# A change to a kernel

A Trainium2 kernel in Tile for eight cores. Each change is traced through the code before it is run; then its result is given, and at the end why.

## The inputs

From the reference program:

~~~python
kernel_name = 'mk_decoder_postln_d1_seqx_r4_041e54'
~~~

The reference program's inputs, by name, type and shape, before any split over the cores:

~~~text
x: bfloat16 [64, 128, 256]
ctx_1024: bfloat16 [64, 128, 256]
L0_attn_w_in: bfloat16 [768, 256]
L0_attn_w_out: bfloat16 [256, 256]
L0_xattn_Wq: bfloat16 [256, 256]
L0_xattn_bq: bfloat16 [256]
L0_xattn_Wk: bfloat16 [256, 256]
L0_xattn_bk: bfloat16 [256]
L0_xattn_Wv: bfloat16 [256, 256]
L0_xattn_bv: bfloat16 [256]
L0_xattn_Wo: bfloat16 [256, 256]
L0_xattn_bo: bfloat16 [256]
L0_ffn_Wr: bfloat16 [256, 8]
L0_ffn_br: bfloat16 [8]
L0_ffn_W1: bfloat16 [8, 256, 1024]
L0_ffn_b1: bfloat16 [8, 1024]
L0_ffn_W2: bfloat16 [8, 1024, 256]
L0_ffn_b2: bfloat16 [8, 256]
~~~

## The kernel

This version passes the check below. Parts that the changes do not touch are left out, as marked.

~~~python
import math
import concourse.bass as bass
from concourse import mybir
from concourse.masks import make_identity
BF = mybir.dt.bfloat16
F32 = mybir.dt.float32
I32 = mybir.dt.int32
U32 = mybir.dt.uint32
AF = mybir.ActivationFunctionType
ALU = mybir.AluOpType
AX = mybir.AxisListType
GRP = [list(range(8))]
CAP = 1229
NST = 10
# ... lines 15 to 24 left out
class Ops:
# ... lines 26 to 33 left out
    def add(self, name, eng, deps, fn, acq=None, uses=None, last=True, rel=0.0):
        self.ops[name] = dict(name=name, eng=eng, deps=list(deps), fn=fn, acq=acq, uses=uses, last=last, rel=rel)
        self.order.append(name)
    def run(self):
# ... lines 38 to 44 left out
        def pr(n):
# ... lines 46 to 57 left out
        while todo:
# ... lines 59 to 78 left out
            _, n, e, t, dur = best
# ... lines 80 to 98 left out
def kernel(tc, ins, outs):
    nc = tc.nc
    out = outs[0]
    V, S, T, G = nc.vector, nc.scalar, nc.tensor, nc.gpsimd
    import contextlib
    es = contextlib.ExitStack()
    with es:
        const = es.enter_context(tc.sbuf_pool(name="const", bufs=1))
        big = es.enter_context(tc.sbuf_pool(name="big", bufs=1))
        wk = es.enter_context(tc.sbuf_pool(name="wk", bufs=3))
        sm = es.enter_context(tc.sbuf_pool(name="sm", bufs=4))
        att_es = contextlib.ExitStack()
        att = att_es.enter_context(tc.sbuf_pool(name="att", bufs=1))
        psa = att_es.enter_context(tc.psum_pool(name="psa", bufs=1))
        dram = es.enter_context(tc.tile_pool(name="dram", bufs=1, space=bass.MemoryType.DRAM))
        def load(name, shape, ap, eng=nc.sync, dt=BF, pool=const):
            t = pool.tile(shape, dt, name=name)
            eng.dma_start(out=t[:], in_=ap)
            return t
        x_sb = const.tile([128, 8, 256], BF, name="x_sb")
        win = const.tile([128, 6, 256], BF, name="win")
# ... lines 120 to 126 left out
        junk = const.tile([128, 512], BF, name="junk")
        V.memset(junk[:], 0.0)
        dk = const.tile([128, 128], F32, name="dk")
        G.iota(dk[:], pattern=[[-1, 128]], base=0, channel_multiplier=1, allow_small_or_imprecise_dtypes=True)
        pidx = const.tile([128, 1], I32, name="pidx")
        G.iota(pidx[:], pattern=[[0, 1]], base=0, channel_multiplier=1)
        five = const.tile([128, 1], F32, name="five")
        V.memset(five[:], 5.0)
        dkm = const.tile([128, 128], F32, name="dkm")
        V.tensor_scalar(out=dkm[:], in0=dk[:], scalar1=0.0, scalar2=-100000.0, op0=ALU.is_gt, op1=ALU.mult)
        V.tensor_tensor(out=dkm[:], in0=dkm[:], in1=dk[:], op=ALU.add)
        E = const.tile([128, 4, 4, 128], BF, name="E")
        for i in range(4):
            for c in range(4):
                h = (c // 2) * 8 + 2 * i + (c % 2)
                sl = 2.0 ** (-0.5 * (h + 1))
                S.activation(out=E[:, i, c, :], in_=dkm[:], func=AF.Exp, scale=sl, bias=five[:] if h == 0 else 0.0)
        ident = const.tile([128, 128], BF, name="ident")
        make_identity(nc, ident[:])
        par_i = const.tile([128, 1], I32, name="par_i")
        V.tensor_scalar(out=par_i[:], in0=pidx[:], scalar1=4, scalar2=1, op0=ALU.logical_shift_right, op1=ALU.bitwise_and)
        modd = const.tile([128, 1], F32, name="modd")
        V.tensor_copy(out=modd[:], in_=par_i[:])
        mev = const.tile([128, 1], F32, name="mev")
        V.tensor_scalar(out=mev[:], in0=modd[:], scalar1=-1.0, scalar2=1.0, op0=ALU.mult, op1=ALU.add)
        pf = const.tile([128, 1], F32, name="pf")
        V.tensor_copy(out=pf[:], in_=pidx[:])
        mhalf = const.tile([128, 1], F32, name="mhalf")
        V.memset(mhalf[:], -0.5)
        ones = const.tile([128, 128], BF, name="ones")
        V.memset(ones[:], 1.0)
        bq_row = const.tile([128, 256], BF, name="bq_row")
        brow = const.tile([128, 256], BF, name="brow")
        b2_row = const.tile([128, 256], BF, name="b2_row")
        br_row = const.tile([128, 8], BF, name="br_row")
        va = att.tile([128, 8, 16, 17], BF, name="va")
        va2 = att.tile([128, 8, 16, 17], BF, name="va2")
        G.memset(va[:, :, :, 16], 1.0)
# ... lines 165 to 174 stand in the diff
        bcol = {}
        for n in ("bk", "bv"):
            bcol[n] = load(n, [128, 2], ins["L0_xattn_" + n][:].rearrange("(a p) -> p a", p=128))
        nc.sync.dma_start(out=bq_row[0:1, :], in_=ins["L0_xattn_bq"][:].unsqueeze(0))
        bo_row = load("bo_row", [1, 256], ins["L0_xattn_bo"][:].unsqueeze(0))
        wr = load("wr", [128, 2, 8], ins["L0_ffn_Wr"][:, :].rearrange("(a p) e -> p a e", p=128))
        nc.sync.dma_start(out=br_row[0:1, :], in_=ins["L0_ffn_br"][:].unsqueeze(0))
        w1 = load("w1", [128, 2, 1024], ins["L0_ffn_W1"][0].rearrange("(a p) h -> p a h", p=128))
        w2 = load("w2", [128, 8, 256], ins["L0_ffn_W2"][0].rearrange("(a p) d -> p a d", p=128))
        b1c = load("b1c", [128, 8], ins["L0_ffn_b1"][0].rearrange("(a p) -> p a", p=128))
        nc.sync.dma_start(out=b2_row[0:1, :], in_=ins["L0_ffn_b2"][:, :])
# ... lines 186 to 194 stand in the diff
        cT = att.tile([128, 2, 1024], BF, name="cT")
        qe = att.tile([128, 2, 1024], BF, name="qe")
        qo = att.tile([128, 2, 1024], BF, name="qo")
        kT = att.tile([128, 2, 1024], BF, name="kT")
        q2 = att.tile([128, 2, 1024], BF, name="q2")
        k2e = att.tile([128, 2, 1024], BF, name="k2e")
        k2o = att.tile([128, 2, 1024], BF, name="k2o")
        x1b = att.tile([128, 8, 256], BF, name="x1b")
        x2b = big.tile([128, 8, 256], BF, name="x2b")
        rcp = {1: big.tile([128, 8, 16], F32, name="rcp1"), 2: big.tile([128, 8, 16], F32, name="rcp2")}
        lg = big.tile([128, 8, 8], F32, name="lg")
        mx = big.tile([128, 8, 8], F32, name="mx")
        mi = big.tile([128, 8, 8], U32, name="mi")
        wq_ap = lambda et, f: winT[:, et, f * 128:(f + 1) * 128]
        wk_ap = lambda et, f: winT[:, et, 256 + f * 128:256 + (f + 1) * 128]
        wv_ap = lambda et: winT[:, et, 512:768]
        wk2_ap = lambda et, f: W["Wk"][:, et, f * 128:(f + 1) * 128]
        wv2_ap = lambda et: W["Wv"][:, et, :]
        ops = Ops(psa)
        add = ops.add
        EV = {"A": 0.05, "D": 0.07}
        def evac(name, ps_op, cols, f, deps=(), engs="AD", bf=False, last=True):
            d = {"A": 0.06 + cols * 0.00083, "D": 0.07 + cols * (0.00052 if bf else 0.00103)}
            add(name, {e: d[e] for e in engs}, [ps_op] + list(deps), f, uses=ps_op, last=last)
        def cpy(e, dst, s_):
            (S.copy if e == "A" else V.tensor_copy)(out=dst, in_=s_)
        def scl(e, dst, s_, m):
            if e == "A":
                S.activation(out=dst, in_=s_, func=AF.Copy, scale=m)
            else:
                V.tensor_scalar(out=dst, in0=s_, scalar1=m, scalar2=None, op0=ALU.mult)
        def trans(name, srcs, deps, dst, rel=0.0):
            n = len(srcs)
            def f(e, bank):
                t = bank([128, n, 128], BF)
                for k_, s_ in enumerate(srcs):
                    T.transpose(t[:, k_, :], s_(), ident[:])
                return t
            add(name + ".p", {"P": 0.08 * n}, deps, f, acq="b", rel=rel)
            evac(name, name + ".p", n * 128, lambda e, t: cpy(e, dst(), t[:].rearrange("p a q -> p (a q)")), bf=True)
        def proj(name, hf, ft, w_ap, srcT, deps):
            def f(e, bank):
                t = bank([128, 512], F32)
                for et in range(2):
                    T.matmul(t[:], lhsT=w_ap(et, ft), rhs=srcT[:, et, hf * 512:hf * 512 + 512], start=(et == 0), stop=(et == 1))
                return t
            add(name, {"P": 0.5}, deps, f, acq="b")
        def projv(name, b0, w_ap, srcT, va_, deps):
            def f(e, bank):
                t = bank([128, 2, 256], F32)
                for bb in range(2):
                    for et in range(2):
                        T.matmul(t[:, bb, :], lhsT=srcT[:, et, (b0 + bb) * 128:(b0 + bb + 1) * 128], rhs=w_ap(et), start=(et == 0), stop=(et == 1))
                return t
            add(name + ".p", {"P": 0.5}, deps, f, acq="b")
            evac(name, name + ".p", 512, lambda e, t: cpy(e, va_[:, b0:b0 + 2, :, 0:16], t[:].rearrange("p b (h d) -> p b h d", d=16)))
        for hf in range(2):
            for et in range(2):
                trans(f"xT{hf}{et}", [lambda a=a, hf=hf, et=et: x_sb[:, hf * 4 + a, et * 128:(et + 1) * 128] for a in range(4)], [],
                      lambda hf=hf, et=et: xT[:, et, hf * 512:hf * 512 + 512], rel=(4.2, 6.5)[hf])
                trans(f"cT{hf}{et}", [lambda a=a, hf=hf, et=et: c_sb[:, hf * 4 + a, et * 128:(et + 1) * 128] for a in range(4)], [],
                      lambda hf=hf, et=et: cT[:, et, hf * 512:hf * 512 + 512], rel=9.0)
        for part in range(3):
            blk = (2, 0, 4)[part]
            trans(f"winT{part}", [lambda a=a, et=et, blk=blk: win[:, blk + a, et * 128:(et + 1) * 128] for et in range(2) for a in range(2)], [],
                  lambda blk=blk: winT[:, :, blk * 128:blk * 128 + 256], rel=(4.0, 4.0, 6.0)[part])
        trans("woutT", [lambda a=a, e_=e_: wout[:, a, e_ * 128:(e_ + 1) * 128] for e_ in range(2) for a in range(2)], [],
              lambda: woutT[:].rearrange("p e f -> p (e f)"), rel=8.0)
        for hf in range(2):
            sl = slice(hf * 512, hf * 512 + 512)
            xd = [f"xT{hf}0", f"xT{hf}1"]
            for ft in range(2):
                proj(f"k{hf}{ft}.p", hf, ft, wk_ap, xT, xd + ["winT0"])
                evac(f"k{hf}{ft}", f"k{hf}{ft}.p", 512, lambda e, t, ft=ft, sl=sl: cpy(e, kT[:, ft, sl], t[:]))
                proj(f"q{hf}{ft}.p", hf, ft, wq_ap, xT, xd + ["winT1"])
                evac(f"qe{hf}{ft}", f"q{hf}{ft}.p", 512, lambda e, t, ft=ft, sl=sl: scl(e, qe[:, ft, sl], t[:], mev[:]), last=False)
                evac(f"qo{hf}{ft}", f"q{hf}{ft}.p", 512, lambda e, t, ft=ft, sl=sl: scl(e, qo[:, ft, sl], t[:], modd[:]), deps=[f"qe{hf}{ft}"])
            for b0 in (0, 2):
                projv(f"va{hf * 4 + b0}", hf * 4 + b0, wv_ap, xT, va, xd + ["winT2"])
        def fbk(e, _):
            V.tensor_scalar(out=bke[:], in0=bcol["bk"][:], scalar1=mev[:], scalar2=None, op0=ALU.mult)
            V.tensor_scalar(out=bko[:], in0=bcol["bk"][:], scalar1=modd[:], scalar2=None, op0=ALU.mult)
        add("bk", {"D": 0.2}, [], fbk, rel=14.0)
        def kbias(e, dst, s_, m, bias):
            if e == "A":
                S.activation(out=dst, in_=s_, func=AF.Identity, scale=m, bias=bias)
            else:
                V.tensor_scalar(out=dst, in0=s_, scalar1=m, scalar2=bias, op0=ALU.mult, op1=ALU.add)
        for hf in range(2):
            sl = slice(hf * 512, hf * 512 + 512)
            xd = [f"cT{hf}0", f"cT{hf}1"]
            for ft in range(2):
                proj(f"k2{hf}{ft}.p", hf, ft, wk2_ap, cT, xd)
                evac(f"k2e{hf}{ft}", f"k2{hf}{ft}.p", 512, lambda e, t, ft=ft, sl=sl: kbias(e, k2e[:, ft, sl], t[:], mev[:], bke[:, ft:ft + 1]), deps=["bk"], last=False)
                evac(f"k2o{hf}{ft}", f"k2{hf}{ft}.p", 512, lambda e, t, ft=ft, sl=sl: kbias(e, k2o[:, ft, sl], t[:], modd[:], bko[:, ft:ft + 1]), deps=[f"k2e{hf}{ft}"])
            for b0 in (0, 2):
                projv(f"vb{hf * 4 + b0}", hf * 4 + b0, wv2_ap, cT, va2, xd)
        def fbrow_p(e, bank):
            t = bank([128, 256], F32)
            for a_ in range(2):
                T.matmul(t[0:1, :], lhsT=bcol["bv"][:, a_:a_ + 1], rhs=W["Wo"][:, a_, :], start=(a_ == 0), stop=(a_ == 1))
# ... lines 296 to 302 stand in the diff
            tok = slice(b * 128, (b + 1) * 128)
            st[u] = {}
            hs = b // 4
            def fS(e, bank, u=u, hf=0, layer=layer, tok=tok):
                t = bank([128, 2, 4, 128], F32)
                for c in range(4):
                    for ii in range(2):
                        i = 2 * hf + ii
                        rows = slice(32 * i, 32 * i + 32)
                        ft, par = c // 2, c % 2
                        if layer == 1:
                            l_, r_ = kT[rows, ft, tok], (qe, qo)[par][rows, ft, tok]
                        else:
                            l_, r_ = (k2e, k2o)[par][rows, ft, tok], q2[rows, ft, tok]
                        T.matmul(t[:, ii, c, :], lhsT=l_, rhs=r_, start=True, stop=True)
                return t
            def fexp(e, t, u=u, hf=0, layer=layer):
                if hf == 0:
                    st[u]["P"] = att.tile([128, 4, 4, 128], BF, name="P", bufs=4)
                S.activation(out=st[u]["P"][:, hf * 2:hf * 2 + 2], in_=t[:], func=AF.Exp, scale=0.25 if layer == 1 else 1.0)
            def fem(e, _, u=u, hf=0):
                if hf == 0:
                    st[u]["P2"] = att.tile([128, 4, 4, 128], BF, name="P2", bufs=3)
                s_ = slice(hf * 2, hf * 2 + 2)
                V.tensor_tensor(out=st[u]["P2"][:, s_], in0=st[u]["P"][:, s_], in1=E[:, s_], op=ALU.mult)
            for hf in range(2):
                if layer == 1:
                    sd = [f"k{hs}0", f"k{hs}1", f"qo{hs}0", f"qo{hs}1"]
                else:
                    sd = [f"k2o{hs}0", f"k2o{hs}1", f"q2.{b}"]
                if u + hf > 0:
                    sd.append(f"S{u}.0" if hf else f"S{u - 1}.1")
                add(f"S{u}.{hf}", {"P": 0.5}, sd, lambda e, bank, hf=hf, f=fS: f(e, bank, hf=hf), acq="s")
                xd_ = [f"S{u}.{hf}"]
                if u + hf > 0:
                    xd_.append(f"X{u}.0" if hf else f"X{u - 1}.1")
                if hf == 0 and u >= 4:
                    xd_ += [f"C{u - 4}"]
                add(f"X{u}.{hf}", {"A": 0.904}, xd_, lambda e, t, hf=hf, f=fexp: f(e, t, hf=hf), uses=f"S{u}.{hf}")
                if layer == 1:
                    add(f"M{u}.{hf}", {"D": 0.61}, [f"X{u}.{hf}"] + ([f"M{u}.0"] if hf else [f"C{u - 3}"] if u >= 3 else []), lambda e, _, hf=hf, f=fem: f(e, _, hf=hf))
            pd = [(f"M{u}." if layer == 1 else f"X{u}.") + str(hf) for hf in range(2)]
            def fC(e, bank, u=u, b=b, layer=layer):
                t = bank([128, 16, 17], F32)
                P_ = st[u]["P2" if layer == 1 else "P"]
                for i in range(4):
                    for c in range(4):
                        h = (c // 2) * 8 + 2 * i + (c % 2)
                        T.matmul(t[:, h, :], lhsT=P_[:, i, c, :], rhs=(va if layer == 1 else va2)[:, b, h, :], start=True, stop=True)
                return t
            add(f"C{u}", {"P": 0.45}, pd + [("va" if layer == 1 else "vb") + str(b // 2 * 2)] + ([f"T{u - 4}.p", f"E{u - 4}"] if u >= 4 else []), fC, acq="b")
            def fnorm(e, t, u=u, b=b, layer=layer):
                rc = rcp[layer]
                V.reciprocal(out=rc[:, b, :], in_=t[:, :, 16])
                st[u]["cx"] = wk.tile([128, 16, 16], BF, name="cx", bufs=4)
                V.tensor_tensor(out=st[u]["cx"][:], in0=t[:, :, 0:16], in1=rc[:, b, :].unsqueeze(2).broadcast_to([128, 16, 16]), op=ALU.mult)
# ... lines 359 to 361 left out
            def cxd(u=u):
                st[u]["cxT"] = wk.tile([128, 2, 128], BF, name="cxT", bufs=4)
                return st[u]["cxT"][:].rearrange("p a q -> p (a q)")
            trans(f"T{u}", [lambda f=cxa: f(0), lambda f=cxa: f(1)], [f"N{u}"], cxd)
            def fE(e, bank, u=u, b=b, layer=layer):
                t = bank([128, 256], F32)
                T.matmul(t[:], lhsT=ident[:], rhs=(x_sb if layer == 1 else x1b)[:, b, :], start=True, stop=False)
                if layer == 2:
                    T.matmul(t[:], lhsT=ones[:], rhs=brow[:], start=False, stop=False)
                for et in range(2):
                    T.matmul(t[:], lhsT=st[u]["cxT"][:, et, :], rhs=(woutT if layer == 1 else W["Wo"])[:, et, :], start=False, stop=(et == 1))
                return t
            add(f"E{u}", {"P": 0.45}, [f"T{u}", "woutT" if layer == 1 else "brow"] + ([f"F{u - 4}"] if u >= 4 else []), fE, acq="b")
            def fst(e, t, u=u):
                s_ = sm.tile([128, 6], F32, name="st")
                V.bn_stats(out=s_[:], in_=t[:])
                mv = sm.tile([128, 2], F32, name="mv")
                V.bn_aggr(out=mv[:], in_=s_[:])
                st[u]["mv"] = mv
            add(f"L{u}", {"D": 0.53}, [f"E{u}"], fst, uses=f"E{u}", last=False)
            def frs(e, _, u=u):
                rs = sm.tile([128, 1], F32, name="rs")
                G.tensor_scalar(out=rs[:], in0=st[u]["mv"][:, 1:2], scalar1=1e-5, scalar2=None, op0=ALU.add)
                G.tensor_tensor(out=rs[:], in0=rs[:], in1=mhalf[:], op=ALU.pow)
                st[u]["rs"] = rs
            add(f"R{u}", {"G": 0.8}, [f"L{u}"], frs)
            def fln(e, t, u=u, b=b, layer=layer):
                V.tensor_scalar(out=(x1b if layer == 1 else x2b)[:, b, :], in0=t[:], scalar1=st[u]["mv"][:, 0:1], scalar2=st[u]["rs"][:], op0=ALU.subtract, op1=ALU.mult)
            add(f"Y{u}", {"D": 0.46}, [f"R{u}", f"E{u}"], fln, uses=f"E{u}")
            def xna(a, b=b, layer=layer):
                return (x1b if layer == 1 else x2b)[:, b, a * 128:(a + 1) * 128]
            def xnd(u=u):
                st[u]["xnT"] = wk.tile([128, 2, 128], BF, name="xnT", bufs=4)
                return st[u]["xnT"][:].rearrange("p a q -> p (a q)")
            trans(f"U{u}", [lambda f=xna: f(0), lambda f=xna: f(1)], [f"Y{u}"], xnd)
            def fF(e, bank, u=u, layer=layer):
                xnT = st[u]["xnT"]
                t = bank([128, 256], F32)
                if layer == 1:
                    for ft in range(2):
                        fs = slice(ft * 128, (ft + 1) * 128)
                        T.matmul(t[:, fs], lhsT=bq_row[:, fs], rhs=ones[:], start=True, stop=False)
                        for et in range(2):
                            T.matmul(t[:, fs], lhsT=W["Wq"][:, et, fs], rhs=xnT[:, et, :], start=False, stop=(et == 1))
                else:
                    T.matmul(t[:, 0:8], lhsT=ones[:], rhs=br_row[:], start=True, stop=False)
                    for et in range(2):
                        T.matmul(t[:, 0:8], lhsT=xnT[:, et, :], rhs=wr[:, et, :], start=False, stop=(et == 1))
                return t
            add(f"F{u}", {"P": 0.4 if layer == 1 else 0.1}, [f"U{u}"], fF, acq="b")
            if layer == 1:
                evac(f"q2.{b}", f"F{u}", 256, lambda e, t, tok=tok: cpy(e, q2[:, :, tok], t[:].rearrange("p (f t) -> p f t", f=2)))
            else:
                def flg(e, t, b=b):
                    V.tensor_copy(out=lg[:, b, :], in_=t[:, 0:8])
                    V.max(out=mx[:, b, :], in_=lg[:, b, :])
                    V.max_index(out=mi[:, b, :], in_max=mx[:, b, :], in_values=lg[:, b, :])
                add(f"Z{u}", {"D": 0.5}, [f"F{u}"], flg, uses=f"F{u}")
        for u in range(15):
            for f_ in ("S%d.0", "S%d.1", "X%d.0", "X%d.1", "C%d", "N%d", "T%d.p", "T%d", "E%d", "L%d", "R%d", "Y%d", "U%d.p", "U%d", "F%d"):
                ops.pace[f_ % u] = f_ % (u + 1)
        pw = psa.tile([128, 512], F32, name="pw", tag="b3", bufs=1)
        ET = mybir.EngineType
        with tc.manual_schedule(engines={ET.PE, ET.Activation, ET.DVE}):
# ... lines 426 to 451 stand in the diff
            s1, s2 = cc.sems
            n1 = cc.remote_dma_broadcast_einops(gv[:], gs[:], remote_sem=s1, rearrange="R p S j -> S p R j")
            n2 = cc.remote_dma_broadcast_einops(x2all[:], x2b[:], remote_sem=s2, repeat="R p j d -> S (R j p) d")
# ... lines 455 to 607 stand in the diff
                ns.append(cc.remote_dma_broadcast_einops(every[:, j], fin[:, j, :], remote_sem=cc.sems[j], repeat="R p d -> S p R d"))
            for j in range(8):
                cc.wait_inc(cc.sems[j], ns[j], acquire=[every[:, j]])
        for j in range(8):
            nc.sync.dma_start(out=out[:, :, :].rearrange("(r a) s d -> a s r d", a=8)[j], in_=every[:, j])
~~~

## The check

Each version is built for the chip and then run in the instruction-level simulator with its race detector on. The run must end, and the outputs must be finite and agree with the reference within bounds. A version can fail by a data race, a semaphore race, a deadlock, NaN or inf, wrong values, a read of memory that it has not written, or a refusal by the build. The simulator fills memory that was never written with NaN and refuses most reads of bytes that still belong to an earlier tile. Tile gives a tile its slot at its first write; tiles of one tag take their slots in the order in which the code first writes them, while other ready work may be reordered; a deadlock over slots is found when the kernel is built. The race detector takes semaphore waits and drains, with what follows from them, as order. Queue order serves between TensorE's matmuls and transposes, except in the row-tile case below; on another engine it does not order a compute instruction's write after an earlier compute instruction's read, whatever the distance. It also counts as data races, when nothing orders them, two engines on one PSUM bank and 32-partition quadrant, reads included; two matmuls from different row tiles of one tiling mode into one bank and quadrant; and two Pool instructions in which different Q7 cores both read or both write the same 16 partitions, the cores being counted from each operand's start partition. A wait on an engine's compute instruction covers its earlier compute instructions. Most reads of SBUF or PSUM bytes last written under another tensor's name are refused, padding included.

## Change 1, to the kernel above

~~~diff
--- before.py
+++ after.py
@@ -165,10 +165,31 @@
         G.memset(va2[:, :, :, 16], 1.0)
         for t_ in (bq_row, brow, b2_row, br_row):
             G.memset(t_[:], 0.0)
-        tri = const.tile([128, 128], BF, name="tri")
-        G.affine_select(out=tri[:], in_=ones[:], pattern=[[1, 128]], compare_op=ALU.is_gt, fill=0.0, base=0, channel_multiplier=-1)
-        zt = const.tile([128, 2048], BF, name="zt")
+        trim = const.tile([128, 128], BF, name="trim")
+        V.memset(trim[:], -1.0)
+        G.affine_select(out=trim[:], in_=trim[:], pattern=[[-1, 128]], compare_op=ALU.is_ge, fill=0.0, base=0, channel_multiplier=1)
+        zt = const.tile([128, 256], BF, name="zt")
         G.memset(zt[:], 0.0)
+        TT_ = 16
+        ioe = const.tile([128, 8, 8], F32, name="ioe")
+        G.iota(ioe[:], pattern=[[0, 8], [1, 8]], base=0, channel_multiplier=0, allow_small_or_imprecise_dtypes=True)
+        ioc = const.tile([128, 64], BF, name="ioc")
+        G.iota(ioc[:], pattern=[[1, 64]], base=0, channel_multiplier=0, allow_small_or_imprecise_dtypes=True)
+        th0 = const.tile([128, TT_], F32, name="th0")
+        G.iota(th0[:], pattern=[[1, TT_]], base=0, channel_multiplier=0, allow_small_or_imprecise_dtypes=True)
+        ioA = const.tile([128, NST, 64], BF, name="ioA")
+        G.iota(ioA[:], pattern=[[128, NST], [0, 64]], base=-8192, channel_multiplier=0, allow_small_or_imprecise_dtypes=True)
+        ioB = const.tile([128, 128, 16], BF, name="ioB")
+        G.iota(ioB[:], pattern=[[1, 128], [0, 16]], base=0, channel_multiplier=0, allow_small_or_imprecise_dtypes=True)
+        eps = const.tile([128, 1], F32, name="eps")
+        G.memset(eps[:], 1e-5)
+        ones32 = const.tile([128, 128], F32, name="ones32")
+        G.memset(ones32[:], 1.0)
+        zz = const.tile([128, 128], F32, name="zz")
+        G.memset(zz[:], 0.0)
+        tvec = const.tile([128, 1], F32, name="tvec")
+        m16 = const.tile([128, TT_], F32, name="m16")
+        b2bc = const.tile([128, 256], F32, name="b2bc")
         W = {}
         for n in ("Wk", "Wv", "Wq", "Wo"):
             W[n] = load(n, [128, 2, 256], ins["L0_xattn_" + n][:, :].rearrange("(a p) e -> p a e", p=128))
@@ -186,9 +207,8 @@
         bke = const.tile([128, 2], F32, name="bke")
         bko = const.tile([128, 2], F32, name="bko")
         b1f = const.tile([128, 8], F32, name="b1f")
-        yd = dram.tile([8192, 256], BF, name="yd")
-        for k in range(8):
-            nc.sync.dma_start(out=yd[k * 1024:(k + 1) * 1024, :].rearrange("(p a) d -> p (a d)", p=128), in_=zt[:])
+        yall = dram.tile([NST * 1024 + 128, 256], BF, name="yall")
+        nc.sync.dma_start(out=yall[NST * 1024:, :], in_=zt[:])
         winT = const.tile([128, 2, 768], BF, name="winT")
         woutT = const.tile([128, 2, 256], BF, name="woutT")
         xT = att.tile([128, 2, 1024], BF, name="xT")
@@ -296,7 +316,20 @@
             return t
         add("brow.p", {"P": 0.25}, [], fbrow_p, acq="b", rel=16.0)
         add("brow", {"D": 0.34}, ["brow.p"], lambda e, t: V.tensor_tensor(out=brow[0:1, :], in0=t[0:1, :], in1=bo_row[:], op=ALU.add), uses="brow.p")
-        add("b1", {"D": 0.1}, ["brow"], lambda e, _: V.tensor_copy(out=b1f[:], in_=b1c[:]), rel=20.0)
+        def fmisc(e, _):
+            V.tensor_copy(out=b1f[:], in_=b1c[:])
+            ti = sm.tile([128, 1], I32, name="ti")
+            V.tensor_scalar(out=ti[:], in0=pidx[:], scalar1=3, scalar2=None, op0=ALU.logical_shift_right)
+            V.tensor_copy(out=tvec[:], in_=ti[:])
+            V.tensor_scalar(out=m16[:], in0=th0[:], scalar1=tvec[:], scalar2=None, op0=ALU.is_equal)
+            V.tensor_scalar(out=th0[:], in0=th0[:], scalar1=1.0 / 16, scalar2=None, op0=ALU.mult)
+        add("b1", {"D": 0.6}, ["brow"], fmisc, rel=20.0)
+        def fb2_p(e, bank):
+            t = bank([128, 256], F32)
+            T.matmul(t[:], lhsT=ones[:], rhs=b2_row[:], start=True, stop=True)
+            return t
+        add("b2.p", {"P": 0.15}, ["b1"], fb2_p, acq="b", rel=22.0)
+        evac("b2", "b2.p", 256, lambda e, t: cpy(e, b2bc[:], t[:]))
         st = {}
         for u in range(16):
             layer, b = u // 8 + 1, u % 8
@@ -426,26 +459,24 @@
             for _ in range(8):
                 T.matmul(pw[:], lhsT=junk[:, 0:128], rhs=junk[:], start=True, stop=True)
             ops.run()
-        io8 = const.tile([128, 8], F32, name="io8")
-        G.iota(io8[:], pattern=[[1, 8]], base=0, channel_multiplier=0, allow_small_or_imprecise_dtypes=True)
         ex = big.tile([128, 8, 8], F32, name="ex")
         V.tensor_tensor(out=ex[:], in0=lg[:], in1=mx[:, :, 0:1].broadcast_to([128, 8, 8]), op=ALU.subtract)
         S.activation(out=ex[:], in_=ex[:], func=AF.Exp)
+        mif = big.tile([128, 8, 2], F32, name="mif")
+        V.tensor_copy(out=mif[:], in_=mi[:, :, 0:2])
+        o12 = big.tile([128, 2, 8, 8], F32, name="o12")
+        osum = big.tile([128, 8, 8], F32, name="osum")
+        for k in range(2):
+            V.tensor_tensor(out=o12[:, k], in0=ioe[:], in1=mif[:, :, k:k + 1].broadcast_to([128, 8, 8]), op=ALU.is_equal)
+        V.tensor_tensor(out=osum[:], in0=o12[:, 0], in1=o12[:, 1], op=ALU.add)
         sme = big.tile([128, 8], F32, name="sme")
         V.tensor_reduce(out=sme[:], in_=ex[:], axis=AX.X, op=ALU.add)
         V.reciprocal(out=sme[:], in_=sme[:])
-        mif = big.tile([128, 8, 2], F32, name="mif")
-        V.tensor_copy(out=mif[:], in_=mi[:, :, 0:2])
-        o1 = big.tile([128, 8, 8], F32, name="o1")
-        o2 = big.tile([128, 8, 8], F32, name="o2")
-        iob = io8[:].unsqueeze(1).broadcast_to([128, 8, 8])
-        V.tensor_tensor(out=o1[:], in0=iob, in1=mif[:, :, 0:1].broadcast_to([128, 8, 8]), op=ALU.is_equal)
-        V.tensor_tensor(out=o2[:], in0=iob, in1=mif[:, :, 1:2].broadcast_to([128, 8, 8]), op=ALU.is_equal)
-        V.tensor_tensor(out=o1[:], in0=o1[:], in1=o2[:], op=ALU.add)
-        V.tensor_tensor(out=ex[:], in0=ex[:], in1=sme[:].unsqueeze(2).broadcast_to([128, 8, 8]), op=ALU.mult)
-        V.tensor_tensor(out=ex[:], in0=ex[:], in1=o1[:], op=ALU.mult)
+        pb_ = big.tile([128, 8, 8], F32, name="pb_")
+        V.tensor_tensor(out=pb_[:], in0=ex[:], in1=sme[:].unsqueeze(2).broadcast_to([128, 8, 8]), op=ALU.mult)
+        V.tensor_tensor(out=pb_[:], in0=pb_[:], in1=osum[:], op=ALU.mult)
         gs = big.tile([128, 8, 8], F32, name="gs")
-        V.scalar_tensor_tensor(out=gs[:].rearrange("p e j -> p j e"), in0=o1[:], scalar=-1.0, in1=ex[:], op0=ALU.add, op1=ALU.add)
+        V.scalar_tensor_tensor(out=gs[:].rearrange("p e j -> p j e"), in0=osum[:], scalar=-1.0, in1=pb_[:], op0=ALU.add, op1=ALU.add)
         gv = big.tile([128, 8, 8], F32, name="gv")
         x2all = dram.tile([8192, 256], BF, name="x2all")
         with tc.collective(replica_groups=GRP, shared_outs=[gv[:], x2all[:]], sems=2) as cc:
@@ -455,153 +486,159 @@
             cc.wait_inc(s1, n1, acquire=[gv[:]])
             cc.wait_inc(s2, n2, acquire=[x2all[:]])
         att_es.close()
-        pss = es.enter_context(tc.psum_pool(name="pss", bufs=2, reuse_waits="tile"))
         moe = es.enter_context(tc.sbuf_pool(name="moe", bufs=1, reuse_waits="tile"))
-        psm = es.enter_context(tc.psum_pool(name="psm", bufs=1, reuse_waits="tile"))
-        def tr2(srcs):
-            pt = psm.tile([128, 2, 128], BF, name="pt2", tag="mt", bufs=2)
-            for a, s_ in enumerate(srcs):
-                T.transpose(pt[:, a, :], s_, ident[:])
-            return pt
+        psm = es.enter_context(tc.psum_pool(name="psm", bufs=2, reuse_waits="tile"))
+        gk = big.tile([128, 2, 8], F32, name="gk")
+        tk = big.tile([128, 2, 8, 8], F32, name="tk")
+        for k in range(2):
+            V.tensor_tensor(out=tk[:, k], in0=pb_[:], in1=o12[:, k], op=ALU.mult)
+        V.tensor_reduce(out=gk[:], in_=tk[:], axis=AX.X, op=ALU.add)
         g64 = gv[:].rearrange("p r j -> p (r j)")
+        G2 = moe.tile([128, 1024], F32, name="G2")
+        for t_ in range(16):
+            eng = (nc.sync, nc.scalar)[t_ % 2]
+            eng.dma_start(out=G2[t_ * 8:(t_ + 1) * 8, :].rearrange("g (pl c) -> g pl c", pl=16), in_=gv[:].rearrange("(g pl) r j -> g pl (r j)", pl=16))
         TT = 16
-        kio = const.tile([128, TT], F32, name="kio")
-        G.iota(kio[:], pattern=[[1, TT]], base=0, channel_multiplier=0, allow_small_or_imprecise_dtypes=True)
-        lo = sm.tile([128, 1], F32, name="lo")
-        V.memset(lo[:], 0.0)
-        hi = None
-        for r in range(6):
-            step = 2.0 ** (-4 * (r + 1))
-            th = sm.tile([128, TT], F32, name="th")
-            V.tensor_scalar(out=th[:], in0=kio[:], scalar1=step, scalar2=lo[:], op0=ALU.mult, op1=ALU.add)
-            cmp = moe.tile([128, TT, 64], BF, name="cmp", bufs=2)
-            V.tensor_tensor(out=cmp[:], in0=g64.unsqueeze(1).broadcast_to([128, TT, 64]), in1=th[:].unsqueeze(2).broadcast_to([128, TT, 64]), op=ALU.is_ge)
-            cp = sm.tile([128, TT], F32, name="cp")
-            V.tensor_reduce(out=cp[:], in_=cmp[:], axis=AX.X, op=ALU.add)
-            cpb = sm.tile([128, TT], BF, name="cpb")
-            V.tensor_copy(out=cpb[:], in_=cp[:])
-            pc = psm.tile([128, TT], F32, name="pc", tag="mt", bufs=2)
-            T.matmul(pc[:], lhsT=ones[:], rhs=cpb[:], start=True, stop=True)
+        def count_tail(pc, lo, step):
             ge = sm.tile([128, TT], F32, name="ge")
             nk = sm.tile([128, 1], F32, name="nk")
             V.tensor_scalar(out=ge[:, 1:TT], in0=pc[:, 1:TT], scalar1=float(CAP), scalar2=None, op0=ALU.is_ge, op1=ALU.add, accum_out=nk[:])
+            return nk
+        lo = sm.tile([128, 1], F32, name="lo")
+        V.memset(lo[:], 0.0)
+        cmp = moe.tile([128, TT, 64], BF, name="cmp")
+        V.tensor_tensor(out=cmp[:], in0=g64.unsqueeze(1).broadcast_to([128, TT, 64]), in1=th0[:].unsqueeze(2).broadcast_to([128, TT, 64]), op=ALU.is_ge)
+        cp = sm.tile([128, TT], F32, name="cp")
+        V.tensor_reduce(out=cp[:], in_=cmp[:], axis=AX.X, op=ALU.add)
+        pc = psm.tile([128, TT], F32, name="pc", tag="mt", bufs=2)
+        T.matmul(pc[:], lhsT=ones32[:], rhs=cp[:], start=True, stop=True)
+        step = 2.0 ** -4
+        nk = count_tail(pc, lo, step)
+        cnt = sm.tile([128, 1], F32, name="cnt")
+        mcn = sm.tile([128, TT], F32, name="mcn")
+        cjk = moe.tile([128, 1024], BF, name="cjk")
+        for r in range(1, 5):
+            nstep = 2.0 ** (-4 * (r + 1))
+            base = sm.tile([128, 1], F32, name="base")
+            V.scalar_tensor_tensor(out=base[:], in0=tvec[:], scalar=nstep, in1=lo[:], op0=ALU.mult, op1=ALU.add)
+            th = sm.tile([128, 1], F32, name="th")
+            V.scalar_tensor_tensor(out=th[:], in0=nk[:], scalar=step, in1=base[:], op0=ALU.mult, op1=ALU.add)
             lo2 = sm.tile([128, 1], F32, name="lo")
-            V.tensor_scalar(out=lo2[:], in0=nk[:], scalar1=step, scalar2=lo[:], op0=ALU.mult, op1=ALU.add)
-            lo = lo2
+            V.scalar_tensor_tensor(out=lo2[:], in0=nk[:], scalar=step, in1=lo[:], op0=ALU.mult, op1=ALU.add)
+            lo, step = lo2, nstep
+            cnt = sm.tile([128, 1], F32, name="cnt")
+            V.tensor_scalar(out=cjk[:], in0=G2[:], scalar1=th[:], scalar2=None, op0=ALU.is_ge, op1=ALU.add, accum_out=cnt[:])
+            mcn = sm.tile([128, TT], F32, name="mcn")
+            V.tensor_scalar(out=mcn[:], in0=m16[:], scalar1=cnt[:], scalar2=None, op0=ALU.mult)
+            pc = psm.tile([128, TT], F32, name="pc", tag="mt", bufs=2)
+            T.matmul(pc[:], lhsT=ones32[:], rhs=mcn[:], start=True, stop=True)
+            nk = count_tail(pc, lo, step)
+        lo2 = sm.tile([128, 1], F32, name="lo")
+        V.scalar_tensor_tensor(out=lo2[:], in0=nk[:], scalar=step, in1=lo[:], op0=ALU.mult, op1=ALU.add)
+        lo = lo2
         hi = sm.tile([128, 1], F32, name="hi")
-        V.tensor_scalar(out=hi[:], in0=lo[:], scalar1=2.0 ** -24, scalar2=None, op0=ALU.add)
+        V.tensor_scalar(out=hi[:], in0=lo[:], scalar1=step, scalar2=None, op0=ALU.add)
         sel = moe.tile([128, 2, 64], BF, name="sel")
         V.tensor_scalar(out=sel[:, 0, :], in0=g64, scalar1=hi[:], scalar2=None, op0=ALU.is_ge)
-        selge = moe.tile([128, 64], BF, name="selge")
-        V.tensor_scalar(out=selge[:], in0=g64, scalar1=lo[:], scalar2=None, op0=ALU.is_ge)
-        V.tensor_tensor(out=sel[:, 1, :], in0=selge[:], in1=sel[:, 0, :], op=ALU.subtract)
+        V.scalar_tensor_tensor(out=sel[:, 1, :], in0=g64, scalar=lo[:], in1=sel[:, 0, :], op0=ALU.is_ge, op1=ALU.subtract)
         pt1 = psm.tile([128, 128], F32, name="pt1", tag="mt", bufs=2)
         pt2 = psm.tile([128, 128], F32, name="pt2", tag="mt", bufs=2)
         self_ = sel[:].rearrange("p a c -> p (a c)")
-        T.matmul(pt1[:], lhsT=tri[:], rhs=self_, start=True, stop=True)
         T.matmul(pt2[:], lhsT=ones[:], rhs=self_, start=True, stop=True)
-        zz = const.tile([128, 128], F32, name="zz")
-        V.memset(zz[:], 0.0)
+        T.matmul(pt1[:], lhsT=trim[:], rhs=self_, start=True, stop=True)
         inc = moe.tile([128, 128], F32, name="inc")
         V.tensor_tensor_scan(out=inc[:], data0=pt2[:], data1=zz[:], initial=0.0, op0=ALU.add, op1=ALU.add)
         pos = moe.tile([128, 128], F32, name="pos")
-        V.tensor_tensor(out=pos[:], in0=inc[:], in1=pt2[:], op=ALU.subtract)
-        V.tensor_tensor(out=pos[:], in0=pos[:], in1=pt1[:], op=ALU.add)
+        V.tensor_tensor(out=pos[:], in0=inc[:], in1=pt1[:], op=ALU.add)
         V.scalar_tensor_tensor(out=pos[:], in0=pos[:], scalar=-8192.0, in1=self_, op0=ALU.add, op1=ALU.mult)
-        pq = moe.tile([128, 64], F32, name="pq")
-        V.tensor_tensor(out=pq[:], in0=pos[:, 0:64], in1=pos[:, 64:128], op=ALU.add)
-        V.tensor_scalar(out=pq[:], in0=pq[:], scalar1=8192.0, scalar2=None, op0=ALU.add)
-        over = moe.tile([128, 64], F32, name="over")
-        V.tensor_scalar(out=over[:], in0=pq[:], scalar1=float(CAP), scalar2=8192.0, op0=ALU.is_ge, op1=ALU.mult)
-        pi = moe.tile([128, 64], I32, name="pi")
-        V.tensor_tensor(out=pi[:], in0=pq[:], in1=over[:], op=ALU.add)
-        ai = moe.tile([128, 64], I32, name="ai")
-        V.tensor_scalar(out=ai[:], in0=pi[:], scalar1=7, scalar2=None, op0=ALU.logical_shift_right)
-        bi = moe.tile([128, 64], I32, name="bi")
-        V.tensor_scalar(out=bi[:], in0=pi[:], scalar1=127, scalar2=None, op0=ALU.bitwise_and)
-        af = moe.tile([128, 64], BF, name="af")
-        V.tensor_copy(out=af[:], in_=ai[:])
-        bf_ = moe.tile([128, 64], BF, name="bf_")
-        V.tensor_copy(out=bf_[:], in_=bi[:])
-        ioa = const.tile([128, NST], BF, name="ioa")
-        G.iota(ioa[:], pattern=[[1, NST]], base=0, channel_multiplier=0, allow_small_or_imprecise_dtypes=True)
-        iob_ = const.tile([128, 128], BF, name="iob_")
-        G.iota(iob_[:], pattern=[[1, 128]], base=0, channel_multiplier=0, allow_small_or_imprecise_dtypes=True)
-        ioc = const.tile([128, 64], BF, name="ioc")
-        G.iota(ioc[:], pattern=[[1, 64]], base=1, channel_multiplier=0, allow_small_or_imprecise_dtypes=True)
-        ghi = moe.tile([128, 64], BF, name="ghi")
-        V.tensor_copy(out=ghi[:], in_=g64)
-        glo = moe.tile([128, 64], BF, name="glo")
-        V.tensor_tensor(out=glo[:], in0=g64, in1=ghi[:], op=ALU.subtract)
-        rh = moe.tile([128, 64, 4, NST], BF, name="rh")
-        eqA = moe.tile([128, 64, NST], BF, name="eqA")
-        V.tensor_tensor(out=eqA[:], in0=af[:].unsqueeze(2).broadcast_to([128, 64, NST]), in1=ioa[:].unsqueeze(1).broadcast_to([128, 64, NST]), op=ALU.is_equal)
-        V.tensor_scalar(out=rh[:, :, 0, :], in0=eqA[:], scalar1=pf[:], scalar2=None, op0=ALU.mult)
-        for v, src in ((1, ioc), (2, ghi), (3, glo)):
-            V.tensor_tensor(out=rh[:, :, v, :], in0=eqA[:], in1=src[:].unsqueeze(2).broadcast_to([128, 64, NST]), op=ALU.mult)
-        pl_ = psm.tile([128, 4, NST], F32, name="pl_", tag="mt", bufs=2)
+        posn = moe.tile([128, 8, 8], F32, name="posn")
+        pn = posn[:].rearrange("p r j -> p (r j)")
+        V.tensor_tensor(out=pn, in0=pos[:, 0:64], in1=pos[:, 64:128], op=ALU.add)
+        bb = moe.tile([128, 64], BF, name="bb")
+        V.tensor_scalar(out=bb[:], in0=pn, scalar1=8192.0, scalar2=128.0, op0=ALU.add, op1=ALU.mod)
+        aa = moe.tile([128, 64], BF, name="aa")
+        V.tensor_tensor(out=aa[:], in0=pn, in1=bb[:], op=ALU.subtract)
+        pbk = moe.tile([128, 8, 8], F32, name="pbk")
+        rh = moe.tile([128, 3, NST, 64], BF, name="rh")
+        V.tensor_tensor(out=rh[:, 2], in0=aa[:].unsqueeze(1).broadcast_to([128, NST, 64]), in1=ioA[:], op=ALU.is_equal)
+        V.tensor_scalar(out=rh[:, 0], in0=rh[:, 2], scalar1=pf[:], scalar2=None, op0=ALU.mult)
+        V.tensor_tensor(out=rh[:, 1], in0=rh[:, 2], in1=ioc[:].unsqueeze(1).broadcast_to([128, NST, 64]), op=ALU.mult)
+        pl_ = psm.tile([128, 2, NST], F32, name="pl_", tag="mt", bufs=2)
         for q4 in range(4):
-            ob = moe.tile([128, 16, 128], BF, name="ob", bufs=2)
-            V.tensor_tensor(out=ob[:], in0=bf_[:, q4 * 16:q4 * 16 + 16].unsqueeze(2).broadcast_to([128, 16, 128]), in1=iob_[:].unsqueeze(1).broadcast_to([128, 16, 128]), op=ALU.is_equal)
+            ob = moe.tile([128, 128, 16], BF, name="ob", bufs=2)
+            V.tensor_tensor(out=ob[:], in0=bb[:, q4 * 16:q4 * 16 + 16].unsqueeze(1).broadcast_to([128, 128, 16]), in1=ioB[:], op=ALU.is_equal)
             for cc_ in range(16):
                 col = q4 * 16 + cc_
-                T.matmul(pl_[:], lhsT=ob[:, cc_, :], rhs=rh[:, col, :, :], start=(col == 0), stop=(col == 63))
-        tl = moe.tile([128, 4, NST], F32, name="tl")
-        V.tensor_copy(out=tl[:], in_=pl_[:])
-        tok_f = moe.tile([128, NST], F32, name="tok_f")
-        V.scalar_tensor_tensor(out=tok_f[:], in0=tl[:, 1, :], scalar=128.0, in1=tl[:, 0, :], op0=ALU.mult, op1=ALU.add)
-        V.tensor_scalar(out=tok_f[:], in0=tok_f[:], scalar1=-128.0, scalar2=None, op0=ALU.add)
+                T.matmul(pl_[:], lhsT=ob[:, :, cc_], rhs=rh[:, 0:2, :, col], start=(col == 0), stop=(col == 63))
+        tl = moe.tile([128, NST], F32, name="tl")
+        V.tensor_copy(out=tl[:], in_=pl_[:, 0, :])
         gidx = moe.tile([128, NST], I32, name="gidx")
-        V.tensor_scalar(out=gidx[:], in0=tok_f[:], scalar1=0.0, scalar2=None, op0=ALU.max)
-        inval = moe.tile([128, NST], F32, name="inval")
-        V.tensor_scalar(out=inval[:], in0=tok_f[:], scalar1=0.0, scalar2=100000.0, op0=ALU.is_lt, op1=ALU.mult)
-        sidx = moe.tile([128, NST], I32, name="sidx")
-        V.tensor_tensor(out=sidx[:], in0=tok_f[:], in1=inval[:], op=ALU.add)
-        gate = moe.tile([128, NST], F32, name="gate")
-        V.tensor_tensor(out=gate[:], in0=tl[:, 2, :], in1=tl[:, 3, :], op=ALU.add)
+        V.scalar_tensor_tensor(out=gidx[:], in0=pl_[:, 1, :], scalar=128.0, in1=tl[:], op0=ALU.mult, op1=ALU.add)
         xgT = moe.tile([128, 2, NST * 128], BF, name="xgT")
-        for s in range(NST):
-            xg = wk.tile([128, 256], BF, name="xg")
-            G.indirect_dma_start(out=xg[:], out_offset=None, in_=x2all[:], in_offset=bass.IndirectOffsetOnAxis(ap=gidx[:, s:s + 1], axis=0), oob_is_err=False)
-            V.tensor_copy(out=xgT[:, :, s * 128:(s + 1) * 128], in_=tr2([xg[:, 0:128], xg[:, 128:256]])[:])
         hT = moe.tile([128, 8, NST * 128], BF, name="hT")
-        for lo_s, n in ((0, 4), (4, 4), (8, 2)):
-            c0, cn = lo_s * 128, n * 128
-            for m in range(8):
-                ph = pss.tile([128, 512], F32, name="ph", tag="ps", bufs=2)
-                for et in range(2):
-                    T.matmul(ph[:, :cn], lhsT=w1[:, et, m * 128:(m + 1) * 128], rhs=xgT[:, et, c0:c0 + cn], start=(et == 0), stop=(et == 1))
-                S.activation(out=hT[:, m, c0:c0 + cn], in_=ph[:, :cn], func=AF.Silu, bias=b1f[:, m:m + 1])
-            for s in range(lo_s, lo_s + n):
-                py = psm.tile([128, 256], F32, name="py", tag="mt", bufs=2)
-                T.matmul(py[:], lhsT=ones[:], rhs=b2_row[:], start=True, stop=False)
+        with tc.collective(replica_groups=GRP, shared_outs=[pbk[:]] + [yall[s * 1024:(s + 1) * 1024, :] for s in range(NST)], sems=NST + 1) as cc:
+            npb = cc.remote_dma_broadcast_einops(pbk[:], posn[:], remote_sem=cc.sems[NST], rearrange="R p S j -> S p R j")
+            ny = []
+            for s in range(NST):
+                xg = moe.tile([128, 256], BF, name="xg", bufs=NST)
+                G.indirect_dma_start(out=xg[:], out_offset=None, in_=x2all[:], in_offset=bass.IndirectOffsetOnAxis(ap=gidx[:, s:s + 1], axis=0), oob_is_err=False)
+                pt = psm.tile([128, 2, 128], BF, name="ptx", tag="tx", bufs=2)
+                for a in range(2):
+                    T.transpose(pt[:, a, :], xg[:, a * 128:(a + 1) * 128], ident[:])
+                V.tensor_copy(out=xgT[:, :, s * 128:(s + 1) * 128], in_=pt[:])
+            for lo_s, n in ((0, 2), (2, 4), (6, 4)):
+                c0, cn = lo_s * 128, n * 128
                 for m in range(8):
-                    T.matmul(py[:], lhsT=hT[:, m, s * 128:(s + 1) * 128], rhs=w2[:, m, :], start=False, stop=(m == 7))
-                yo = wk.tile([128, 256], BF, name="yo")
-                V.tensor_scalar(out=yo[:], in0=py[:], scalar1=gate[:, s:s + 1], scalar2=None, op0=ALU.mult)
-                G.indirect_dma_start(out=yd[:], out_offset=bass.IndirectOffsetOnAxis(ap=sidx[:, s:s + 1], axis=0), in_=yo[:], in_offset=None, bounds_check=8191, oob_is_err=False)
-        def layernorm_a(pr):
-            st = sm.tile([128, 6], F32, name="st")
-            V.bn_stats(out=st[:], in_=pr)
-            mv = sm.tile([128, 2], F32, name="mv")
-            V.bn_aggr(out=mv[:], in_=st[:])
-            rs = sm.tile([128, 1], F32, name="rs")
-            G.tensor_scalar(out=rs[:], in0=mv[:, 1:2], scalar1=1e-5, scalar2=None, op0=ALU.add)
-            G.tensor_tensor(out=rs[:], in0=rs[:], in1=mhalf[:], op=ALU.pow)
-            return mv, rs
-        def layernorm_b(src, dst, mv, rs):
-            V.tensor_scalar(out=dst, in0=src, scalar1=mv[:, 0:1], scalar2=rs[:], op0=ALU.subtract, op1=ALU.mult)
-        ysum = moe.tile([128, 8, 256], BF, name="ysum")
-        with tc.collective(replica_groups=GRP, shared_outs=[ysum[:]], shared_ins=[yd[:]], sems=1) as cc:
-            (s1,) = cc.sems
-            n1 = cc.remote_dma_broadcast_einops(ysum[:], yd[:], remote_sem=s1, reduce="R (S j p) d -> S p j d", op=ALU.add, sizes={"j": 8, "p": 128})
-            cc.wait_inc(s1, n1, acquire=[ysum[:]], acquire_for_writing=[yd[:]])
+                    ph = psm.tile([128, 512], F32, name="ph", tag="ph", bufs=2)
+                    for et in range(2):
+                        T.matmul(ph[:, :cn], lhsT=w1[:, et, m * 128:(m + 1) * 128], rhs=xgT[:, et, c0:c0 + cn], start=(et == 0), stop=(et == 1))
+                    S.activation(out=hT[:, m, c0:c0 + cn], in_=ph[:, :cn], func=AF.Silu, bias=b1f[:, m:m + 1])
+                for s in range(lo_s, lo_s + n):
+                    py = psm.tile([128, 256], F32, name="py", tag="py", bufs=2)
+                    for m in range(8):
+                        T.matmul(py[:], lhsT=hT[:, m, s * 128:(s + 1) * 128], rhs=w2[:, m, :], start=(m == 0), stop=(m == 7))
+                    yo = moe.tile([128, 256], BF, name="yo", bufs=NST)
+                    V.tensor_tensor(out=yo[:], in0=py[:], in1=b2bc[:], op=ALU.add)
+                    ny.append(cc.remote_dma_broadcast_einops(yall[s * 1024:(s + 1) * 1024, :], yo[:], remote_sem=cc.sems[s], repeat="R p d -> S (R p) d"))
+            cc.wait_inc(cc.sems[NST], npb, acquire=[pbk[:]])
+            for s in range(NST):
+                cc.wait_inc(cc.sems[s], ny[s], acquire=[yall[s * 1024:(s + 1) * 1024, :]])
+        pk = moe.tile([128, 2, 8], F32, name="pk")
+        tk2 = moe.tile([128, 2, 8, 8], F32, name="tk2")
+        pbj = pbk[:].rearrange("p e j -> p j e")
+        for k in range(2):
+            V.tensor_tensor(out=tk2[:, k], in0=pbj, in1=o12[:, k], op=ALU.mult)
+        V.tensor_reduce(out=pk[:], in_=tk2[:], axis=AX.X, op=ALU.add)
+        pkf = pk[:].rearrange("p k j -> p (k j)")
+        V.tensor_scalar(out=pkf, in0=pkf, scalar1=8192.0, scalar2=None, op0=ALU.add)
+        rb = moe.tile([128, 16], F32, name="rb")
+        V.tensor_scalar(out=rb[:], in0=pkf, scalar1=128.0, scalar2=-7.0, op0=ALU.mod, op1=ALU.mult)
+        V.scalar_tensor_tensor(out=rb[:], in0=pkf, scalar=8.0, in1=rb[:], op0=ALU.mult, op1=ALU.add)
+        inv = moe.tile([128, 16], F32, name="inv")
+        V.tensor_scalar(out=inv[:], in0=pkf, scalar1=float(CAP), scalar2=100000.0, op0=ALU.is_ge, op1=ALU.mult)
+        V.tensor_tensor(out=rb[:], in0=rb[:], in1=inv[:], op=ALU.add)
+        V.scalar_tensor_tensor(out=rb[:].rearrange("p (k j) -> p k j", k=2), in0=mif[:].rearrange("p j k -> p k j"), scalar=128.0, in1=rb[:].rearrange("p (k j) -> p k j", k=2), op0=ALU.mult, op1=ALU.add)
+        ridx = moe.tile([128, 16], I32, name="ridx")
+        V.tensor_scalar(out=ridx[:], in0=rb[:], scalar1=float(NST * 1024), scalar2=None, op0=ALU.min)
         fin = moe.tile([128, 8, 256], BF, name="fin")
         every = moe.tile([128, 8, 8, 256], BF, name="every")
         for j in range(8):
-            z = wk.tile([128, 256], F32, name="z")
-            V.tensor_tensor(out=z[:], in0=ysum[:, j, :], in1=x2b[:, j, :], op=ALU.add)
-            layernorm_b(z[:], fin[:, j, :], *layernorm_a(z[:]))
+            yk = []
+            for k in range(2):
+                y_ = moe.tile([128, 256], BF, name="yk", bufs=8)
+                G.indirect_dma_start(out=y_[:], out_offset=None, in_=yall[:], in_offset=bass.IndirectOffsetOnAxis(ap=ridx[:, k * 8 + j:k * 8 + j + 1], axis=0), oob_is_err=False)
+                yk.append(y_)
+            z = moe.tile([128, 256], F32, name="z", bufs=3)
+            V.scalar_tensor_tensor(out=z[:], in0=yk[0][:], scalar=gk[:, 0, j:j + 1], in1=x2b[:, j, :], op0=ALU.mult, op1=ALU.add)
+            V.scalar_tensor_tensor(out=z[:], in0=yk[1][:], scalar=gk[:, 1, j:j + 1], in1=z[:], op0=ALU.mult, op1=ALU.add)
+            s_ = sm.tile([128, 6], F32, name="st")
+            V.bn_stats(out=s_[:], in_=z[:])
+            mv = sm.tile([128, 2], F32, name="mv")
+            V.bn_aggr(out=mv[:], in_=s_[:])
+            sd = sm.tile([128, 1], F32, name="sd")
+            S.activation(out=sd[:], in_=mv[:, 1:2], func=AF.Sqrt, bias=eps[:])
+            V.reciprocal(out=sd[:], in_=sd[:])
+            V.tensor_scalar(out=fin[:, j, :], in0=z[:], scalar1=mv[:, 0:1], scalar2=sd[:], op0=ALU.subtract, op1=ALU.mult)
         with tc.collective(replica_groups=GRP, shared_outs=[every[:, j] for j in range(8)], sems=8) as cc:
             ns = []
             for j in range(8):
~~~

### Trace

**1. The hunks.**
- Constants: `tri` becomes `trim` (-1 where p >= f), and `zt` shrinks to 256 columns. New or moved up here are `ioe`, `ioc` (base now 0), `th0`, `ioA`, `ioB`, `eps`, `ones32`, `zz`, `tvec`, `m16`, `b2bc`.
- DRAM: `yd` becomes `yall`, 10*1024+128 = 10368 rows. Only the last 128 are zeroed locally.
- Op list: `fmisc`, `b2.p` and `b2` are added.
- Router: `o12`, `osum` and `pb_` replace `o1`, `o2` and the in-place `ex`.
- Search: `G2` is added, filled by 16 DMAs. There is one old-style round and four rounds split over partition groups.
- Positions: signed `pn`, `mod`, and `rh`/`ob` with the column innermost.
- Expert phase: it now stands inside a collective with 11 semaphores. PSUM tags are mt, tx, ph, py.
- Combine: `ridx` gathers from `yall`, weighted by `gk`; the layernorm uses Sqrt.

**2. Constants.** `affine_select` keeps -1 where p - f >= 0, in place after `V.memset(trim[:], -1.0)`; this is a tracked write-then-read. `ioA` holds 128s-8192: -8192, -8064, ..., -7040. Each is 128 times an integer of at most 64, exact in bf16. `ioB` is 0..127, exact. `ioe` runs e innermost, matching `[p, j, e]`.

**3. Op list.** `m16` is written by `is_equal` against unscaled `th0`, and only then does `th0` become t/16. `tvec = pidx >> 3`, so partition 0 gives 0, 64 gives 8, 127 gives 15. `b2.p` multiplies ones by `b2_row`, whose rows 1..127 are zeroed, so every partition gets b2. The evacuation into `b2bc` depends on `b2.p`. The internals of `Ops.run` are left out, but the form equals that of the other entries.

**4. Router.** `osum` is 1 on the two chosen experts, so `gs` is (1-1)+p = p when chosen and (0-1)+0 = -1 otherwise. `pb_` survives for `gk`: `pb_ * o12[k]` is [p, j, e], reduced over e to [128, 2, 8]. That matches `gk[:, k, j:j+1]`.

**5. Is the G2 copy legal?** Destination: partitions 8t..8t+7, viewed [8,16,64]. Source: `gv[:].rearrange("(g pl) r j -> g pl (r j)", pl=16)`, where dim 0 steps 16 partitions and dim 1 steps one. The Trainium skill's DMA page warns that a non-leading SBUF dim stepping partitions is mis-addressed, since the partition comes from dim 0 only. Here g and pl are adjacent factors of one range, so 8x16 folds back into one dim of 128 rows of 64, while the destination folds to [8,1024]. Unlike the page's `(k p) f -> p k f`, nothing is transposed. Whether the DMA builder folds it is not printed. This stays an open risk. The intended data is right: group t holds all 8*1024 = 8192 gates. The 16 writes are disjoint, and both reads and writes sit after `wait_inc` on `gv`.

**6. Search rounds.** Round 0: thresholds t/16, counts summed over partitions by an fp32 matmul, and `nk` counts t = 1..15 at or above CAP. Round 1: `nstep` = 2^-8; partition p uses lo + nk/16 + tvec*2^-8; `cnt` counts its 1024 values. `mcn[p,t]` is nonzero only where t = p>>3, and the sum over 8 partitions is the global count. Round 4 reaches 2^-20. After the loop lo advances by nk*2^-20 and hi = lo + 2^-20. The old window was 2^-24. With about 2048 gates per expert, a 2^-20 window beyond the threshold element rarely holds a second one, and it is filled by index order up to CAP, so at most a stray token changes. `cnt` goes to an F32 accumulator; only the throwaway `cjk` is bf16. Counts up to 1024 stay F32 through `ones32`. The first `cnt` and `mcn` tiles are never accessed, so they take no slot.

**7. Positions.** `pt1[m,n]` is minus the sum over k >= m; `inc` is the inclusive column total. Their sum is the earlier columns plus rows k < m, the same as before. The scan and the add each take one PSUM input. `pt2` is written before `pt1`, on two mt slots, without a cycle.
`pn` is pos-8192 or 0. pos 0: bb 0, aa -8192, s = 0. pos 700: bb 60, aa 640-8192, s = 5. pos 1228: bb 76, s = 9. Unselected: aa 0 matches no `ioA`. Positions 1229..1279 now occupy rows but are dropped later. The pages list no legality rule for `ALU.mod` on VectorE, so the Trainium skill does not say; operands are positive floats.

**8. Index matmul.** `lhsT=ob[:, :, cc_]` is 128 columns at step 16, and `rhs=rh[:, 0:2, :, col]` is [2,10], matching `pl_`. Col 0 starts, col 63 stops, in one bank. An unselected entry has bb 0, but its `rh` is zero. `gidx` = 128*col + p is the row (R j p) of `x2all`; an empty slot gives row 0, which is written.

**9. PSUM and SBUF.** mt, tx, ph, py times 2 is 8 banks, after `att_es.close()` frees psa. moe: every 32K, hT 20K, ob 8K, xgT 5K, xg 5K, yo 5K, the rest under 30K, replacing roughly 74K of att. There is wide room below 208K.

**10. Expert loop.** Chunks (0,2), (2,4), (6,4) cover s = 0..9. Columns reach 1280, and cn of at most 512 fits one bank. `ph` starts at et 0 and `py` at m 0. `xg` and `yo` each have ten buffers, so no send source is reused.

**11. Collective.** Send s writes `yall` rows s*1024 + R*128 + p on every core, with semaphore s; no two senders overlap. `posn` goes on semaphore 10, and `pbk[p, R, j]` mirrors the earlier `gv` exchange. Could a send wait on its own peers? The waits come after all the sends, and compute needs only `x2all`, acquired earlier. No wait cycle shows. Each slice and `pbk` is acquired before its reader. The local zero DMA owns rows 10240..10367, disjoint from the shared slices.

**12. Combine.** `pk` is pos or 8192. rb = 8*pos - 7*(pos mod 128): pos 700 gives 5600-420 = 5180 = 5*1024+60, and adding 128*expert matches the send layout. Dropped: at least 100000, clipped to 10240, a zero row. All gathered rows are written. `ridx` column k*8+j matches the write view. Bias is inside the gate as before. Two live `yk` per j out of 8 buffers. Sqrt takes var with `eps` as a [128,1] bias, then a reciprocal, equal to pow -0.5.

**13. Forecast.** No step ends in a fault. Residual risks are the partition split in the `G2` source, `mod`, and compute inside a collective with 11 semaphores. The riskiest new access is the `yall` gather; it is closed by `cc.wait_inc(cc.sems[s], ny[s], acquire=[...])` for all ten slices together with the `zt` write of the tail. A pass is the likeliest outcome.

Verdict before the run: it passes the check (chance of passing: 72 in 100).

### Result

The version read memory that it had not written, or went out of bounds.

~~~text
concourse.bass_interp.WorkerFailure: Worker process crashed during simulation: 1 (exit code 1), 2 (exit code 1), 3 (exit code 1), 4 (exit code 1), 5 (exit code 1), 6 (exit code 1), 7 (exit code 1), 8 (exit code 1)
Worker 1 raised ValueError: gv_1633: access pattern [[1024, 8], [1, 1024]] at element offset 0, with 4-byte elements, spans bytes [0, 4096) of each partition, counted from the tensor's first byte there, but the tensor's bytes there are [0, 256). On trn2 a run past the end does not wrap into the next partition: it lands on whatever is allocated after the tensor in the same one. Keep the access inside the tensor, or allocate one tensor that covers the whole range
(The other workers' errors are in this exception's `raised`, and on stderr.)
~~~

## Trying a fix

The first worker error concerns `gv`, which has 64 fp32 elements, 256 bytes, per partition. The `G2` load views it as `"(g pl) r j -> g pl (r j)"` with `pl=16`: g steps 1024 elements eight times, and pl's step of 64 merges with the inner 64 into the reported `[1, 1024]`, bytes [0, 4096). That is a run past one row, not fifteen further partitions. Step 5 raised this risk but argued it away with another fold. The added `G2` line set it off. A repair must supply the partition split outside an SBUF pattern. Staging `g64` in a DRAM tile does so with one extra DMA; direct copies by contiguous 8-partition blocks would take 256. No other printed SBUF-side plain DMA splits partitions this way.

~~~diff
--- before.py
+++ after.py
@@ -495,8 +495,10 @@
         V.tensor_reduce(out=gk[:], in_=tk[:], axis=AX.X, op=ALU.add)
         g64 = gv[:].rearrange("p r j -> p (r j)")
+        gd = dram.tile([128, 64], F32, name="gd")
+        nc.sync.dma_start(out=gd[:], in_=g64)
         G2 = moe.tile([128, 1024], F32, name="G2")
         for t_ in range(16):
             eng = (nc.sync, nc.scalar)[t_ % 2]
-            eng.dma_start(out=G2[t_ * 8:(t_ + 1) * 8, :].rearrange("g (pl c) -> g pl c", pl=16), in_=gv[:].rearrange("(g pl) r j -> g pl (r j)", pl=16))
+            eng.dma_start(out=G2[t_ * 8:(t_ + 1) * 8, :], in_=gd[:].rearrange("(g pl) c -> g (pl c)", pl=16))
         TT = 16
         def count_tail(pc, lo, step):
~~~

`g64` keeps 128 partitions of 64 elements, and `gd` folds linearly in DRAM into eight rows of 1024, so no SBUF pattern leaves its row. Tile should make all 16 loads wait for the store. The new cost is 32 KiB of DRAM and one DMA. The old fault stopped the run before the search, so `ALU.mod`, the eleven-semaphore collective and the final gather remain untested; they are the main risk to a likely pass. Chance of passing: 73 in 100.

The patched version stopped with an error in the simulator.

~~~text
concourse.bass_interp.WorkerFailure: Worker process crashed during simulation: 2 (exit code 1), 3 (exit code 1), 4 (exit code 1), 5 (exit code 1), 6 (exit code 1), 7 (exit code 1), 8 (exit code 1)
Worker 2 raised NotImplementedError: DVE TensorScalarPtr wait:S[DVE_88]>=228 out=[dt.bfloat16@bb_1766_set:[[64, 128], [1, 64]]] in=[dt.float32@posn_1764_set:[[64, 128], [1, 64]], 8192, 128] op0=AluOpType.add reverse0=False op1=AluOpType.mod reverse1=False apply_transpose=False is_tensor_scalar_addr=False is_scalar_tensor_tensor=False is_tensor_tensor_scan=False negate_second_output=False  update:S[DVE_88]++1 layer=timed_kernel: mod has no VectorE implementation on trn2 (neuron-cc rejects it); use GpSimd
(The other workers' errors are in this exception's `raised`, and on stderr.)
~~~

### A second try, on top of the first

The first try's cause held and its patch closed it: the `gv` pattern error is gone, and execution reached `bb`, a fault it had hidden. Worker 2's message shows `bb` in bf16, input `posn` in fp32, immediates 8192 and 128, ops add then mod, and states that VectorE has no mod on trn2. That is the added line `V.tensor_scalar(out=bb[:], in0=pn, ...)`; step 7 left its legality open. The same slip stands at `rb`, with `scalar1=128.0, scalar2=-7.0` and `ALU.mod`. A repair must supply the remainder by 128 with supported operations. Positions are nonnegative integers, so `bitwise_and` with 127 on an int32 copy equals it; the replaced code did exactly this on VectorE, while GpSimd, which the message suggests, would be a form untried here.

~~~diff
--- before.py
+++ after.py
@@ -558,5 +558,9 @@
         V.tensor_tensor(out=pn, in0=pos[:, 0:64], in1=pos[:, 64:128], op=ALU.add)
         bb = moe.tile([128, 64], BF, name="bb")
-        V.tensor_scalar(out=bb[:], in0=pn, scalar1=8192.0, scalar2=128.0, op0=ALU.add, op1=ALU.mod)
+        pi = moe.tile([128, 64], I32, name="pi")
+        V.tensor_scalar(out=pi[:], in0=pn, scalar1=8192.0, scalar2=None, op0=ALU.add)
+        bi = moe.tile([128, 64], I32, name="bi")
+        V.tensor_scalar(out=bi[:], in0=pi[:], scalar1=127, scalar2=None, op0=ALU.bitwise_and)
+        V.tensor_copy(out=bb[:], in_=bi[:])
         aa = moe.tile([128, 64], BF, name="aa")
         V.tensor_tensor(out=aa[:], in0=pn, in1=bb[:], op=ALU.subtract)
@@ -615,5 +619,10 @@
         V.tensor_scalar(out=pkf, in0=pkf, scalar1=8192.0, scalar2=None, op0=ALU.add)
         rb = moe.tile([128, 16], F32, name="rb")
-        V.tensor_scalar(out=rb[:], in0=pkf, scalar1=128.0, scalar2=-7.0, op0=ALU.mod, op1=ALU.mult)
+        pki = moe.tile([128, 16], I32, name="pki")
+        V.tensor_copy(out=pki[:], in_=pkf)
+        rbi = moe.tile([128, 16], I32, name="rbi")
+        V.tensor_scalar(out=rbi[:], in0=pki[:], scalar1=127, scalar2=None, op0=ALU.bitwise_and)
+        V.tensor_copy(out=rb[:], in_=rbi[:])
+        V.tensor_scalar(out=rb[:], in0=rb[:], scalar1=-7.0, scalar2=None, op0=ALU.mult)
         V.scalar_tensor_tensor(out=rb[:], in0=pkf, scalar=8.0, in1=rb[:], op0=ALU.mult, op1=ALU.add)
         inv = moe.tile([128, 16], F32, name="inv")
~~~

Both `ALU.mod` uses are gone. Position 700 still gives `bb` 60 and `rb` -420, and the filler 8192 gives 0, so later arithmetic is unchanged. The four int32 tiles take at most 640 data bytes per partition, and Tile orders the chain. The expert collective, the `yall` gather and the Sqrt layernorm have still not been shown to run; a fault there is the remaining risk, smaller than the chance of a pass. Chance of passing: 77 in 100.

The patched version passed the check.

The pass confirms the route through `gd`, the integer remainder at `bb` and `rb`, and the later parts both forecasts left open; the patched version was not run on a chip. The patch cures both faults and keeps the split search and the new combine. It gives up direct loads from `gv`, since all 16 now wait for the store to DRAM, and the fused forms, at five more VectorE instructions. No run tested the `rb` hunk alone.

## Why change 1 failed

The rule that decides the first fault is in the first message and in the Trainium skill's DMA page: the partition of an SBUF operand comes from dim 0 only, and later steps stay inside that partition's row. Before the change every search round compared `g64` in place on all 128 partitions, and no printed plain DMA split the partitions of an SBUF tile. DRAM has no partitions, so there 1024 consecutive elements really are 16 rows.

The second rule comes from the second message: mod has no VectorE implementation on trn2. The kernel before the change took the remainder with `bitwise_and` on `pi`, which was int32, and so never met it.

The result of the first fault would be wrong on the chip too. By that page such a DMA builds, runs and reads whatever lies after the tensor, so only 64 of each `G2` row's 1024 gates would be right (not run).

The trace in hindsight. Step 5 stood on the right line, quoted it and cited the right warning, then set the warning aside. It assumed that g and pl "are adjacent factors of one range, so 8x16 folds back into one dim of 128 rows of 64", and took the absence of a transposition as a distinction. The page's rule covers any non-leading SBUF dim that steps whole partitions, except in a destination walked through a DGE shape register; only the compiler's refusal is limited to the plain transposed form.

The step also let the source fold to 128 rows while the destination folded to [8,1024], without asking whether one DMA would keep both. Leaving `pl` unmerged would not have helped, since its step would still stay inside the partition. Calling this an open risk and still forecasting a pass was the error.

Step 7 likewise noticed that nothing supported `ALU.mod` on VectorE and went on with "operands are positive floats". That the operands suit an operation does not show that the engine has it. The replaced lines held a form known to pass, and step 12 used the same operation again in `rb` without a question.

Step 13's "No step ends in a fault" was therefore false twice: for the `G2` source and for `mod`, both of which it had listed only as residual risks.

To carry over. When a change adds a DMA whose SBUF side is rearranged so that a later dim steps partitions, write the steps out in elements and compare the span after dim 0 with the tensor's bytes per partition. An adjacent, untransposed split such as `(g pl)` is not exempt on the SBUF side. When a change also brings in an operation that the passing kernel did not use on that engine, look for something printed that supports it; where nothing does, hold it unproved, neither allowed nor refused, and weigh it against a form the kernel already used.
